# A change to a kernel

A Trainium2 kernel in Tile for eight cores. Each change is traced through the code before it is run; then its result is given, and at the end why.

## The inputs

From the reference program:

~~~python
kernel_name = 'mk_seq_postln_d2_jaxref_r4_5e042b'
~~~

The reference program's inputs, by name, type and shape, before any split over the cores:

~~~text
L0_attn_x: bfloat16 [8, 512, 256]
L0_attn_Wq: bfloat16 [256, 256]
L0_attn_bq: bfloat16 [256]
L0_attn_Wk: bfloat16 [256, 256]
L0_attn_bk: bfloat16 [256]
L0_attn_Wv: bfloat16 [256, 256]
L0_attn_bv: bfloat16 [256]
L0_attn_Wo: bfloat16 [256, 256]
L0_attn_bo: bfloat16 [256]
L0_attn_gamma: bfloat16 [256]
L0_attn_beta: bfloat16 [256]
L0_ffn_weight: bfloat16 [256, 256]
L1_attn_Wq: bfloat16 [256, 256]
L1_attn_Wkv: bfloat16 [128, 256]
L1_attn_Wproj: bfloat16 [256, 256]
L1_ffn_q_w: bfloat16 [1024, 256]
L1_ffn_k_w: bfloat16 [1024, 256]
L1_ffn_v_w: bfloat16 [64, 256, 128]
L1_ffn_o_w: bfloat16 [64, 128, 256]
L1_ffn_sel_v_w: bfloat16 [64, 256]
L1_ffn_sel_o_w: bfloat16 [64, 256]
L1_ffn_route_scale: bfloat16 [1]
~~~

## The kernel

This version passes the check below. Parts that the changes do not touch are left out, as marked.

~~~python
import heapq
import math
from contextlib import ExitStack as _Stack
import ml_dtypes
import numpy as np
from concourse import mybir
BF = mybir.dt.bfloat16
F32 = mybir.dt.float32
ALU = mybir.AluOpType
ACT = mybir.ActivationFunctionType
AX = mybir.AxisListType
NT = 4
CORES = ("core_a", "core_b", "hbm")
def input_shard_spec():
    return {"L0_attn_x": (CORES, None, None)}
def _const_tables():
    ident = np.eye(128, dtype=np.float32)
    p = np.arange(128)
    masks = (p[:, None] // 16 == np.arange(8)[None, :]).astype(np.float32)
    theta = 1.0 / 10000.0 ** (np.arange(0, 16, 2, dtype=np.float32) / 16)
    fr = np.arange(512, dtype=np.float32)[:, None] * theta[None, :]
    cos = np.concatenate([np.cos(fr), np.cos(fr)], axis=1)
    sin = np.concatenate([-np.sin(fr), np.sin(fr)], axis=1)
    cs = np.concatenate([cos, sin], axis=1).reshape(NT, 128, 32).transpose(1, 0, 2).reshape(128, NT * 32)
    return np.concatenate([ident, masks, cs], axis=1).astype(ml_dtypes.bfloat16)
class _Plan:
    def __init__(self):
        self.free = {}
        self.begin(0.0)
    def begin(self, t):
        self.cur, self.end, self.last, self.top = t, {}, None, t
    def op(self, eng, dur):
        t = self.cur + (0.15 if self.last not in (None, eng) else 0.0)
        t = max(t, self.free.get(eng, 0.0)) + dur
        self.free[eng] = self.end[eng] = self.cur = t
        self.last = eng
        self.top = max(self.top, t)
class _Eng:
    def __init__(self, plan, eng, name):
        self._p, self._e, self._n = plan, eng, name
        self._rows = 128
    def _cost(self, m, a, k):
        aps = [v for v in list(a) + list(k.values()) if hasattr(v, "shape") and hasattr(v, "dtype")]
        out = k.get("out", a[0] if a else None)
        n = math.prod(out.shape[1:])
        if self._n == "T":
            rows = k["lhsT"].shape[0] if "lhsT" in k else 128
            extra = 0.108 if rows != self._rows else 0.0
            self._rows = rows
            return extra + max((0.45 if self._p.cur < 65 else 0.56) * n / 1000, 0.03)
        if self._n == "S":
            return (0.26 if hasattr(k.get("bias"), "shape") and hasattr(k.get("scale"), "shape") else 0.06) + 0.833 * n / 1000
        if self._n == "G":
            return 0.15 + 0.85 * n / 1000
        if m == "reciprocal":
            return 0.05 + 0.0066 * n
        if m in ("bn_stats", "tensor_reduce"):
            n = max(math.prod(v.shape[1:]) for v in aps)
        return 0.065 + (1.04 if any(v.dtype == F32 and math.prod(v.shape[1:]) > 8 for v in aps) else 0.52) * n / 1000
    def __getattr__(self, m):
        f = getattr(self._e, m)
        def call(*a, **k):
            self._p.op(self._n, self._cost(m, a, k))
            return f(*a, **k)
        return call
def kernel(tc, ins, outs):
    nc = tc.nc
    out = outs[0]
    ins = {k: v[tuple(slice(None) for _ in v.shape)] for k, v in ins.items()}
    consts_np = _const_tables()
    consts_d = nc.inline_tensor(consts_np, name="ktab")
    bad = _emit(tc, ins, out, consts_d, consts_np.shape[1], False)
    with tc.If(bad != 0):
        _emit(tc, ins, out, consts_d, consts_np.shape[1], True)
def _emit(tc, ins, out, consts_d, n_consts, safe):
    nc = tc.nc
    plan = _Plan()
    V, S, G, T = (_Eng(plan, e, n) for e, n in ((nc.vector, "V"), (nc.scalar, "S"), (nc.gpsimd, "G"), (nc.tensor, "T")))
    Y, SQ, GQ = nc.sync, nc.scalar, nc.gpsimd
    with (
        tc.sbuf_pool(name="persist", bufs=1) as pp,
        tc.sbuf_pool(name="work", bufs=2) as wp,
        tc.tile_pool(name="dscr", bufs=1, space=_dram()) as dp,
# ... lines 84 to 86 left out
        tc.tile_pool(name="psc", bufs=3, space=_psum()) as psc,
        tc.tile_pool(name="pmm", bufs=3, space=_psum()) as pmm,
        tc.tile_pool(name="poa", bufs=2, space=_psum()) as poa,
    ):
        e2 = stk2.enter_context(tc.tile_pool(name="mid", bufs=1))
        ep = stk.enter_context(tc.tile_pool(name="early", bufs=1))
        tok = {"mm": [0.0] * 3, "sc": [0.0] * 3, "p0": [0.0] * 5, "p0s": [0.0] * 4, "qz": [0.0] * (1 if safe else 2), "p1": [0.0] * 6, "acc": [0.0] * 2, "xg": [0.0] * 2, "wc0": [0.0] * 2, "wc1": [0.0] * 4}
        def take(r):
            t = min(tok[r]) if tok[r] else plan.cur
            if tok[r]:
                tok[r].remove(t)
            else:
                owed[r] = owed.get(r, 0) + 1
            plan.cur = max(plan.cur, t)
        owed = {}
        def give(r, n=1):
            for _ in range(n):
                if owed.get(r):
                    owed[r] -= 1
                else:
                    tok[r].append(plan.cur)
        def avail(r, n=1):
            while len(tok[r]) < n or sorted(tok[r])[n - 1] > plan.cur + 0.3:
                yield max(0.25, sorted(tok[r])[n - 1] - plan.cur) if len(tok[r]) >= n else 0.25
        def mm():
            take("mm")
            return pmm.tile([128, 512], F32, tag="mm", name="mm")
        def mmb():
            take("mm")
            return pmm.tile([128, 1024], BF, tag="mm", name="mmb")
        x_sb = ep.tile([128, NT, 256], BF, name="x_sb")
        Y.dma_start(out=x_sb[:], in_=ins["L0_attn_x"][0].rearrange("(n p) d -> p n d", p=128))
        consts = pp.tile([128, n_consts], BF, name="consts")
        SQ.dma_start(out=consts[:], in_=consts_d[:, :])
# ... lines 121 to 123 left out
        def wload(name, eng, pool=None, tag=None):
            w = ins[name]
            kw = dict(tag=tag, bufs=2) if tag else {}
            t = (pool or ep).tile([128, w.shape[0] // 128, w.shape[1]], BF, name=name + "_sb", **kw)
            eng.dma_start(out=t[:], in_=w.rearrange("(k p) n -> p k n", p=128))
            return t
        wq0 = wload("L0_attn_Wq", Y)
        wk0 = wload("L0_attn_Wk", SQ)
        wv0 = wload("L0_attn_Wv", Y)
        with nc.allow_non_contiguous_dma(reason="small bias columns"):
            bq = ep.tile([128, 2, 1], BF, name="bq")
            Y.dma_start(out=bq[:], in_=ins["L0_attn_bq"].rearrange("(k p o) -> p k o", p=128, o=1))
            bk = ep.tile([128, 2, 1], BF, name="bk")
            Y.dma_start(out=bk[:], in_=ins["L0_attn_bk"].rearrange("(k p o) -> p k o", p=128, o=1))
        rows = ep.tile([128, 4, 256], BF, name="rows")
        G.memset(rows[:, 1, :], 0.0)
        GQ.dma_start(out=rows[0:1, 1, :], in_=ins["L0_attn_bo"].unsqueeze(0))
        bo_row = rows[:, 1, :]
        for j, nm in ((0, "L0_attn_bv"), (2, "L0_attn_gamma"), (3, "L0_attn_beta")):
            GQ.dma_start(out=rows[:, j, :], in_=ins[nm].unsqueeze(0).to_broadcast([128, 256]))
        bv_b, _, gam_b, bet_b = (rows[:, j, :] for j in range(4))
        rs_b = pp.tile([128, 1], BF, name="rs_b")
        GQ.dma_start(out=rs_b[:], in_=ins["L1_ffn_route_scale"].unsqueeze(0).to_broadcast([128, 1]))
        wo0 = wload("L0_attn_Wo", Y)
        wt_n = wload("L0_ffn_weight", SQ)
        wq1_n = wload("L1_attn_Wq", Y)
        wkv1_n = wload("L1_attn_Wkv", SQ)
        wp1_n = wload("L1_attn_Wproj", Y)
        sel_n = ep.tile([128, 256], BF, name="sel_n")
        Y.dma_start(out=sel_n[0:64, :], in_=ins["L1_ffn_sel_v_w"][:, :])
        Y.dma_start(out=sel_n[64:128, :], in_=ins["L1_ffn_sel_o_w"][:, :])
        qw_n = wload("L1_ffn_q_w", Y, wp, "xg")
        kw_n = wload("L1_ffn_k_w", Y, wp, "xg")
        vw = pp.tile([128, 64, 2, 128], BF, name="vw")
        vsrc = ins["L1_ffn_v_w"].rearrange("e (k p) n -> p e k n", p=128)
        for h in range(8):
            Y.dma_start(out=vw[:, 8 * h:8 * h + 8], in_=vsrc[:, 8 * h:8 * h + 8])
        SQ.preload_act_table_set("natural_log_exp_and_others")
        eps_t = pp.tile([128, 1], F32, name="eps_t")
        G.memset(eps_t[:], 1e-5)
        one_t = pp.tile([128, 1], F32, name="one_t")
        G.memset(one_t[:], 1.0)
        ones = pp.tile([128, 128], F32, name="ones")
        G.memset(ones[:], 1.0)
        ones_b = pp.tile([128, 128], BF, name="ones_b")
        G.memset(ones_b[:], 1.0)
        def tpose(dst_slices, src_slices, evac):
            n = len(src_slices)
            ps = mmb()
            for j, s in enumerate(src_slices):
                T.transpose(ps[:, 128 * j:128 * j + 128], s, ident)
            yield 0.0
            evac(dst_slices, ps[:, 0:128 * n])
            give("mm")
        def vcopy(o, i):
            V.tensor_copy(o, i)
        def scopy(o, i):
            S.copy(o, i)
        rden_all = pp.tile([128, NT, 40], F32, name="rden_all")
        hm = wp.tile([128, 8, 128], BF, tag="gb", bufs=2, name="hm")
        G.tensor_copy(hm[:], hmask.unsqueeze(2).to_broadcast([128, 8, 128]))
        xT = ep.tile([128, 2, 512], BF, name="xT")
# ... lines 186 to 188 left out
        xb = ep.tile([128, NT, 256], F32, name="xb")
        q0T = ep.tile([128, 2, 512], BF, name="q0T")
        k0T = ep.tile([128, 2, 512], BF, name="k0T")
        v0 = ep.tile([128, NT, 16, 17], BF, name="v0")
# ... lines 193 to 204 left out
        flags = set()
        def need(f):
            while f not in flags:
                yield 0.5
        def g_v0():
            for n in range(NT):
                yield from avail("mm")
                ps = mm()
                for k in range(2):
                    T.matmul(ps[:, 0:256], lhsT=xT[:, k, 128 * n:128 * n + 128], rhs=wv0[:, k, :], start=k == 0, stop=k == 1)
                yield 0.0
                V.tensor_tensor(out=v0[:, n, :, 0:16], in0=ps[:, 0:256].rearrange("p (h d) -> p h d", h=16),
                                in1=bv_b.rearrange("p (h d) -> p h d", h=16), op=ALU.add)
                give("mm")
                flags.add(("v0", n))
                yield 0.1
        def g_xb():
            for n in range(NT):
                G.tensor_tensor(out=xb[:, n], in0=x_sb[:, n], in1=bet_b, op=ALU.add)
                flags.add(("xb", n))
                yield 0.1
        ternT = e2.tile([128, 2, 256], BF, name="ternT")
        wqkv1T = e2.tile([128, 2, 384], BF, name="wqkv1T")
        wp1T = e2.tile([128, 2, 256], BF, name="wp1T")
        selT = e2.tile([128, 2, 128], BF, name="selT")
        qwT = e2.tile([128, 2, 1024], BF, name="qwT")
        kwT = e2.tile([128, 2, 1024], BF, name="kwT")
        tsc = pp.tile([128, 3], F32, name="tsc")
        def g_tern():
            wabs = ep.tile([128, 512], BF, tag="tneg", name="wabs")
            asum = ep.tile([128, 1], F32, name="asum")
# ... lines 236 to 246 left out
            tern = ep.tile([128, 2, 256], BF, name="tern")
            tneg = ep.tile([128, 2, 256], BF, tag="tneg", name="tneg")
# ... lines 249 to 252 left out
            for c in range(2):
                yield from avail("mm")
                yield from tpose(ternT[:, c, :], [tern[:, r, 128 * c:128 * c + 128] for r in range(2)], vcopy)
                yield 0.1
            flags.add("tern")
        def g_w1():
            for c in range(2):
                yield from avail("mm")
                yield from tpose(wqkv1T[:, c, :], [wq1_n[:, 0, 128 * c:128 * c + 128], wq1_n[:, 1, 128 * c:128 * c + 128],
                                        wkv1_n[:, 0, 128 * c:128 * c + 128]], vcopy)
                yield 0.1
            for c in range(2):
                yield from avail("mm")
                yield from tpose(wp1T[:, c, :], [wp1_n[:, r, 128 * c:128 * c + 128] for r in range(2)], vcopy)
                yield 0.1
            yield from avail("mm")
            yield from tpose(selT[:].rearrange("p c n -> p (c n)"), [sel_n[:, 0:128], sel_n[:, 128:256]], vcopy)
            flags.add("w1")
            yield 0.1
        def g_wqk():
            for dst, src in ((kwT, kw_n), (qwT, qw_n)):
                for c in range(2):
                    for r0 in (0, 4):
                        yield from avail("mm")
                        yield from tpose(dst[:, c, 128 * r0:128 * r0 + 512],
                              [src[:, r, 128 * c:128 * c + 128] for r in range(r0, r0 + 4)], vcopy)
                        yield 0.1
            flags.add("wqk")
        def ln_stats(src, sl):
            st = wp.tile([128, 6], F32, tag="st" + sl, bufs=2, name="st")
            V.bn_stats(st[:], src)
            mv = wp.tile([128, 2], F32, tag="mv" + sl, bufs=2, name="mv")
            V.bn_aggr(mv[:], st[:])
            rstd = wp.tile([128, 1], F32, tag="rstd" + sl, bufs=2, name="rstd")
            yield 0.0
            S.activation(rstd[:], mv[:, 1:2], ACT.Ln, bias=eps_t[:])
            S.activation(rstd[:], rstd[:], ACT.Exp, scale=-0.5)
            yield 0.0
            return mv, rstd
        def ln_apply(dst, src, mv, rstd):
            V.tensor_scalar(out=dst, in0=src, scalar1=mv[:, 0:1], scalar2=rstd[:], op0=ALU.subtract, op1=ALU.mult)
        def ln_apply_act(dst, src, mv, rstd, sl):
            nb = wp.tile([128, 1], F32, tag="nb" + sl, bufs=2, name="nb")
            V.tensor_scalar(out=nb[:], in0=mv[:, 0:1], scalar1=rstd[:], scalar2=-1.0, op0=ALU.mult, op1=ALU.mult)
            yield 0.0
            S.activation(dst, src, ACT.Identity, scale=rstd[:], bias=nb[:])
        def tr_tok(src, tag):
            t = wp.tile([128, 2, 128], BF, tag=tag, bufs=1, name=tag)
            yield from avail("mm")
            yield from tpose(t[:].rearrange("p c n -> p (c n)"), [src[:, 0:128], src[:, 128:256]], vcopy)
            return t
        k1T = e2.tile([128, NT, 128], BF, name="k1T")
        v1 = e2.tile([128, NT, 4, 17], BF, name="v1")
        G.memset(v1[:, :, :, 16:17], 1.0)
        qpad = [e2.tile([128, 4, 4, 32], BF, name=f"qpad{i}") for i in range(2)]
        kpad = [e2.tile([128, 4, 32], BF, name=f"kpad{i}") for i in range(2)]
# ... lines 309 to 311 left out
        x3 = pp.tile([128, NT, 256], F32, name="x3")
        x3T = pp.tile([128, 2, 512], BF, name="x3T")
        qfT = pp.tile([128, 8, 512], BF, name="qfT")
        kfT = pp.tile([128, 8, 512], BF, name="kfT")
        vf = pp.tile([128, NT, 8, 129], BF, name="vf")
        G.memset(vf[:, :, :, 128:129], 1.0)
        gT = pp.tile([128, 512], BF, name="gT")
        god = dp.tile([NT, 128, 128], BF, name="god")
        OFF = [0.0, 0.1, 0.2, 0.3]
        def one_hot(h):
            return ident[:, h:h + 1].to_broadcast([128, 128])
        def negmax(nm, col, blocks, lhsT, masks):
            yield from avail("mm")
            ps = mm()
            w = 0
            for blk in blocks:
                T.matmul(ps[:, w:w + blk.shape[-1]], lhsT=lhsT, rhs=blk, start=True, stop=True)
                w += blk.shape[-1]
            yield 0.0
            sS = wp.tile([128, 512], F32, tag="sS", bufs=1, name="sS")
            V.tensor_copy(sS[:, 0:w], ps[:, 0:w])
            give("mm")
            for n, (pat, base, cm) in masks:
                G.affine_select(out=sS[:, n:n + 128], in_=sS[:, n:n + 128], pattern=[[pat, 128]], compare_op=ALU.is_ge,
                                fill=-3e38, base=base, channel_multiplier=cm)
            mx = wp.tile([128, 1], F32, tag="mx", bufs=2, name="mx")
            V.tensor_reduce(out=mx[:], in_=sS[:, 0:w], axis=AX.X, op=ALU.max)
            V.tensor_scalar(out=nm[:, col:col + 1], in0=mx[:], scalar1=-1.0, scalar2=None, op0=ALU.mult)
            yield 0.0
        def nm_tile(tag):
            nm = wp.tile([128, 128], BF, tag="nm" + tag, bufs=1, name="nm")
            G.memset(nm[:], 0.0)
            return nm
        def nm_transpose(nm, dst):
            yield from avail("mm")
            yield from tpose(dst, [nm[:]], vcopy)
        def g_exp0(i, j, p0, sc, cnt):
            S.activation(p0[:, j].rearrange("p h t -> p (h t)"), sc[:], ACT.Exp, scale=0.25)
            give("sc")
            if j == i:
                yield 0.0
                G.affine_select(out=p0[:, j], in_=p0[:, j], pattern=[[0, 4], [1, 128]], compare_op=ALU.is_ge,
                                fill=0.0, base=0, channel_multiplier=-1)
                yield 0.0
                cnt[0] += 1
        def g_exp1(i, j, jj, p1, sc, cnt):
            S.activation(p1[:, jj].rearrange("p r t -> p (r t)"), sc[:], ACT.Exp, scale=0.25)
            give("sc")
            yield 0.0
            if j == i:
                pat, base, cm = [[0, 4], [1, 128]], 0, -1
            else:
                pat, base, cm = [[0, 4], [-1, 128]], -1, 1
            G.affine_select(out=p1[:, jj], in_=p1[:, jj], pattern=pat, compare_op=ALU.is_ge, fill=0.0, base=base,
                            channel_multiplier=cm)
            yield 0.0
            cnt[0] += 1
        slots = [0, 1, 2, 3]
        VOFF = 0.4
        def g_main(i):
            nk = i + 1
            p0s, cnt, off = {}, [0], OFF[i]
            if i:
                yield from need(("p0", i - 1))
            yield from avail("qz")
            take("qz")
            qz = ep.tile([128, 16, 128], BF, tag="qz", bufs=1 if safe else 2, name="qz")
            for c in range(2):
                V.tensor_tensor(out=qz[:, 8 * c:8 * c + 8, :], in0=q0T[:, c, 128 * i:128 * i + 128].unsqueeze(1).to_broadcast([128, 8, 128]),
                                in1=hm[:], op=ALU.mult)
                yield 0.0
            if safe:
                nm = nm_tile("0")
                for h in range(16):
                    yield from negmax(nm, h, [k0T[:, h // 8, 0:128 * nk]], qz[:, h, :], [(128 * i, (-1, 0, 1))])
                nmT = wp.tile([128, 128], BF, tag="nmT0", bufs=1, name="nmT")
                yield from nm_transpose(nm, nmT[:])
            pt = "p0" if i > 1 else "p0s"
            for hg in range(4):
                yield from avail(pt)
                take(pt)
                p0 = ep.tile([128, 4 if i > 1 else 2, 4, 128], BF, tag=pt, bufs=5 if i > 1 else 4, name="p0")
                p0s[hg] = p0
                for j in range(nk):
                    yield from avail("sc")
                    take("sc")
                    sc = psc.tile([128, 512], F32, tag="sc", name="sc")
                    T.matmul(sc[:], lhsT=k0T[:, hg // 2, 128 * j:128 * j + 128], rhs=qz[:, 4 * hg:4 * hg + 4, :], start=True, stop=not safe)
                    if safe:
                        for r in range(4):
                            T.matmul(sc[:, 128 * r:128 * r + 128], lhsT=one_hot(4 * hg + r), rhs=nmT[:], start=False, stop=r == 3)
                    push(plan.cur, off, g_exp0(i, j, p0, sc, cnt))
                    yield 0.0
            give("qz")
            flags.add(("p0", i))
            yield 0.1
            yield from need(("v0", i))
# ... lines 409 to 423 left out
            o = wp.tile([128, 16, 16], BF, tag="oo" + sl, bufs=1, name="o0")
# ... lines 425 to 437 left out
            y = wp.tile([128, 256], F32, tag="bf" + sl, bufs=1, name="y0")
# ... lines 439 to 442 left out
            pre = wp.tile([128, 256], F32, tag="pre" + sl, bufs=1, name="pre")
# ... lines 444 to 447 left out
            x1 = wp.tile([128, 256], BF, tag="xx" + sl, bufs=1, name="x1")
            ln_apply(x1[:], pre[:], mv, rstd)
            x1r = wp.tile([128, 256], F32, tag="xr" + sl, bufs=1, name="x1r")
# ... lines 451 to 461 left out
            pre = wp.tile([128, 256], F32, tag="pre" + sl, bufs=1, name="pre")
# ... lines 463 to 466 left out
            x2 = wp.tile([128, 256], BF, tag="xx" + sl, bufs=1, name="x2")
            ln_apply(x2[:], pre[:], mv, rstd)
            x2r = wp.tile([128, 256], F32, tag="xr" + sl, bufs=1, name="x2r")
# ... lines 470 to 481 left out
            sq = wp.tile([128, 20, 16], F32, tag="bf" + sl, bufs=1, name="sq")
            S.activation(sq[:], qk, ACT.Square)
            S.copy(v1[:, i, :, 0:16], ps[:, 320:384].rearrange("p (h d) -> p h d", d=16))
            ss = wp.tile([128, 20], F32, tag="ss" + sl, bufs=1, name="ss")
# ... lines 486 to 495 left out
            qn = wp.tile([128, 20, 16], BF, tag="ba" + sl, bufs=1, name="qn")
            V.tensor_tensor(out=qn[:], in0=qk, in1=ss[:].unsqueeze(2).to_broadcast([128, 20, 16]), op=ALU.mult)
            give("mm")
            ra = wp.tile([128, 20, 16], BF, tag="bb" + sl, bufs=1, name="ra")
            rb = wp.tile([128, 20, 16], BF, tag="bc" + sl, bufs=1, name="rb")
# ... lines 501 to 510 left out
            qT = wp.tile([128, 4, 128], BF, tag="bq" + sl, bufs=1, name="q1T")
# ... lines 512 to 528 left out
            if safe:
# ... lines 530 to 534 left out
                nmT1 = wp.tile([128, 128], BF, tag="nmT1", bufs=1, name="nmT1")
                yield from nm_transpose(nm, nmT1[:])
            for g in range(4):
                yield from avail("p1")
                take("p1")
                p1 = e2.tile([128, 2, 4, 128], BF, tag="p1", bufs=6, name="p1")
                p1s.append(p1)
                yield from avail("sc", nj)
                for jj, j in enumerate(js):
                    take("sc")
                    sc = psc.tile([128, 512], F32, tag="sc", name="sc")
# ... lines 546 to 568 left out
            o = wp.tile([128, 16, 16], BF, tag="oo" + sl, bufs=1, name="o1")
# ... lines 570 to 580 left out
            pre = wp.tile([128, 256], F32, tag="pre" + sl, bufs=1, name="pre")
# ... lines 582 to 585 left out
            x3b = wp.tile([128, 256], BF, tag="xx" + sl, bufs=1, name="x3b")
# ... lines 587 to 593 left out
            x3l = wp.tile([128, 256], BF, tag="oo" + sl, bufs=1, name="x3l")
# ... lines 595 to 606 left out
            lg = wp.tile([128, 16, 8], F32, tag="ba" + sl, bufs=1, name="lg")
            V.tensor_copy(lg[:].rearrange("p g e -> p (g e)"), ps[:, 0:128])
            pe = wp.tile([128, 16, 8], F32, tag="bb" + sl, bufs=1, name="pe")
# ... lines 610 to 614 left out
            m1 = wp.tile([128, 16], F32, tag="m1" + sl, bufs=1, name="m1")
            yield 0.0
            V.tensor_reduce(out=m1[:], in_=lg[:], axis=AX.X, op=ALU.max)
            eq = wp.tile([128, 16, 8], F32, tag="bf" + sl, bufs=1, name="eq")
            V.tensor_tensor(out=eq[:], in0=lg[:], in1=m1[:].unsqueeze(2).to_broadcast([128, 16, 8]), op=ALU.is_ge)
            l2 = wp.tile([128, 16, 8], F32, tag="bc" + sl, bufs=1, name="l2")
            V.scalar_tensor_tensor(out=l2[:], in0=eq[:], scalar=-3e38, in1=lg[:], op0=ALU.mult, op1=ALU.add)
            m2 = wp.tile([128, 16], F32, tag="m2" + sl, bufs=1, name="m2")
# ... lines 623 to 626 left out
            sm = wp.tile([128, 16], F32, tag="sm" + sl, bufs=1, name="sm")
# ... lines 628 to 631 left out
            gt = wp.tile([128, 16, 8], BF, tag="bq" + sl, bufs=1, name="gt")
# ... lines 633 to 637 left out
            yield 0.0
            V.tensor_copy(gT[:, ts], pst[:, 0:128])
            give("mm")
            slots.append(slot)
            Y.dma_start(out=god[i], in_=gT[:, ts])
            yield 0.1
            vq.append((plan.cur + 5.0, i))
            if not vbusy:
                vbusy.append(1)
                push(plan.cur + 5.0, VOFF, g_v())
            yield from need("wqk")
            for wT, dst in ((kwT, kfT), (qwT, qfT)):
                for h0 in (0, 4):
                    yield from avail("mm")
                    ps = mm()
                    for h in range(4):
                        for k in range(2):
                            T.matmul(ps[:, 128 * h:128 * h + 128], lhsT=wT[:, k, 128 * (h0 + h):128 * (h0 + h) + 128],
                                     rhs=x3T[:, k, ts], start=k == 0, stop=k == 1)
                    yield 0.0
                    S.copy(dst[:, h0:h0 + 4, ts], ps[:].rearrange("p (h t) -> p h t", h=4))
                    give("mm")
                    yield "T"
            mains.append(i)
            if len(mains) == NT:
                push(plan.cur, 0.0, g_att("a"))
                push(plan.cur + 0.5, 0.0, g_att("b"))
        mains, mstk = [], _Stack()
        vq, vbusy, vdone, parked = [], [], [], []
        def g_vmm(i, h, ps, xg):
            h4 = h % 4
            for e in range(8):
                for k in range(2):
                    T.matmul(ps[:, 128 * h4:128 * h4 + 128], lhsT=xg[:, k, e, :], rhs=vw[:, 8 * h + e, k, :],
                             start=e == 0 and k == 0, stop=e == 7 and k == 1)
            give("xg")
            if h4 < 3:
                return
            yield 0.0
            hh = h // 4
            S.copy(vf[:, i, hh * 4:hh * 4 + 4, 0:128], ps[:].rearrange("p (h d) -> p h d", h=4))
            give("acc")
            vdone.append(i)
            if len(vdone) == 2 * NT:
                mstk.close()
                for off, g in parked:
                    push(plan.cur, off, g)
            yield 0.0
        def g_v():
            while vq:
                t, i = vq.pop(0)
                if t > plan.cur:
                    yield t - plan.cur
                ts = slice(128 * i, 128 * i + 128)
                for hh in range(2):
                    yield from avail("acc")
                    take("acc")
                    ps = poa.tile([128, 512], F32, tag="acc", name="vacc")
                    for h4 in range(4):
                        h = hh * 4 + h4
                        if h % 2 == 0:
                            gb = wp.tile([128, 2, 8, 128], BF, tag="gb", bufs=2, name="gb")
                            Y.dma_start(out=gb[:].rearrange("p h e t -> p (h e t)"),
                                        in_=god[i, 8 * h:8 * h + 16, :].rearrange("e t -> (e t)").unsqueeze(0).to_broadcast([128, 2048]))
                        yield from avail("xg")
                        take("xg")
                        xg = wp.tile([128, 2, 8, 128], BF, tag="xg", bufs=2, name="xg")
                        for k in range(2):
                            V.tensor_tensor(out=xg[:, k], in0=x3T[:, k, ts].unsqueeze(1).to_broadcast([128, 8, 128]),
                                            in1=gb[:, h % 2], op=ALU.mult)
                            if k == 0:
                                yield 0.0
                        push(plan.cur + 0.1, 0.4, g_vmm(i, h, ps, xg))
                        yield 0.0
            vbusy.clear()
        heap = []
        seq = iter(range(10**9))
        early = [9]
        def push(t, off, g):
            heapq.heappush(heap, (t + off, next(seq), t, off, g))
        def run():
            while heap:
                _, _, t, off, g = heapq.heappop(heap)
                plan.begin(t)
                assert t < 5000.0, "emission order is stuck"
                try:
                    r = next(g)
                except StopIteration:
                    continue
                if r == "park":
                    if len(vdone) < 2 * NT:
                        parked.append((off, g))
                    else:
                        push(plan.cur, off, g)
                elif isinstance(r, str):
                    push(plan.end.get(r, plan.cur), off, g)
                else:
                    push(plan.top + max(r, 0.2), off, g)
        late = {}
        def left_early():
            early[0] -= 1
            if early[0]:
                return
            stk.close()
            late["lp"] = lp = ltk.enter_context(tc.tile_pool(name="late", bufs=1, reuse_waits="tile"))
            late["mine"] = lp.tile([128, NT, 256], BF, name="mine")
            late["ow"] = ow = lp.tile([128, 64, 256], BF, name="ow")
            osrc = ins["L1_ffn_o_w"].rearrange("e p d -> p e d")
            def g_ow():
                for h in range(8):
                    Y.dma_start(out=ow[:, 8 * h:8 * h + 8], in_=osrc[:, 8 * h:8 * h + 8])
                    yield 4.0
            push(plan.cur, 0.0, g_ow())
        def early_chain(g):
            yield from g
            left_early()
        heads = [(qh, h) for qh in range(2) for h in range(8)]
        oacc, wctx = {}, {}
        oq, obusy = [], []
        def g_att(w):
            lp = late["lp"]
            while heads:
                qh, h = heads.pop(0)
                qs = slice(256 * qh, 256 * qh + 256)
                gb = lp.tile([128, 2, 8, 128], BF, tag="gbo" + w, name="gbo")
                Y.dma_start(out=gb[:].rearrange("p n e t -> p n (e t)"),
                            in_=god[2 * qh:2 * qh + 2, 64 + 8 * h:72 + 8 * h, :].rearrange("n e t -> n (e t)").unsqueeze(0).to_broadcast([128, 2, 1024]))
                pf = lp.tile([128, NT, 256], BF, tag="pf" + w, name="pf")
                if safe:
                    nmTf = wp.tile([128, 256], BF, tag="nmTf" + w, bufs=1, name="nmTf")
                    for q in range(2):
                        nm = nm_tile("f" + w)
                        yield from negmax(nm, h, [kfT[:, h, :]], qfT[:, h, 256 * qh + 128 * q:256 * qh + 128 * q + 128], [])
                        yield from nm_transpose(nm, nmTf[:, 128 * q:128 * q + 128])
                for j2 in range(2):
                    yield from avail("sc")
                    take("sc")
                    sc = psc.tile([128, 2, 256], F32, tag="sc", name="sc")
                    for j in range(2):
                        T.matmul(sc[:, j, :], lhsT=kfT[:, h, 128 * (2 * j2 + j):128 * (2 * j2 + j) + 128],
                                 rhs=qfT[:, h, qs], start=True, stop=not safe)
                        if safe:
                            T.matmul(sc[:, j, :], lhsT=one_hot(h), rhs=nmTf[:], start=False, stop=True)
                    yield 0.0
                    S.activation(pf[:, 2 * j2:2 * j2 + 2, :], sc[:], ACT.Exp, scale=1.0 / math.sqrt(128.0))
                    give("sc")
                    yield "T" if j2 == 0 else 0.1
                yield "park"
                yield from avail("mm")
                av = mm()
                for q in range(2):
                    for j in range(NT):
                        T.matmul(av[:, 129 * q:129 * q + 129], lhsT=pf[:, j, 128 * q:128 * q + 128], rhs=vf[:, j, h, :],
                                 start=j == 0, stop=j == NT - 1)
                yield 0.1
                avv = av[:, 0:258].rearrange("p (q d) -> p q d", q=2)
                rd = rden_all[:, 2 * qh:2 * qh + 2, 32 + h:33 + h]
                V.reciprocal(rd, avv[:, :, 128:129])
                ctx = wp.tile([128, 2, 128], BF, tag="ctx" + w, bufs=1, name="ctx")
                V.tensor_tensor(out=ctx[:], in0=avv[:, :, 0:128], in1=rd.to_broadcast([128, 2, 128]), op=ALU.mult)
                give("mm")
                ndone.append(h)
                if len(ndone) == 16 and not safe:
                    push(plan.cur + 0.2, 1.0, g_flag())
                yield 0.1
                yield from avail("mm")
# ... lines 804 to 807 left out
                ctxT = wp.tile([128, 256], BF, tag="ctxT" + w, bufs=1, name="ctxT")
                S.copy(ctxT[:], pst[:, 0:256])
                give("mm")
                yield 0.1
                for q in range(2):
                    yield from avail(f"wc{q}")
                    take(f"wc{q}")
                    wc = lp.tile([128, 8, 128], BF, tag=f"wc{q}", bufs=(2, 4)[q], name="wc")
                    cq = slice(128 * q, 128 * q + 128)
                    V.tensor_tensor(out=wc[:], in0=ctxT[:, cq].unsqueeze(1).to_broadcast([128, 8, 128]), in1=gb[:, q], op=ALU.mult)
                    wctx[2 * qh + q, h] = wc
                    lag = 0 if q == 0 or qh == 0 else 2
                    if h >= lag:
                        oq.append((2 * qh + q, h - lag))
                    if h == 7:
                        oq.extend((2 * qh + q, hh) for hh in range(8 - lag, 8))
                    if not obusy:
                        obusy.append(1)
                        push(plan.cur + 0.1, 0.3, g_o())
                yield 0.1
        def g_o():
            ow = late["ow"]
            while oq:
                i, h = oq.pop(0)
                if i not in oacc:
                    yield from avail("acc")
                    take("acc")
                    oacc[i] = poa.tile([128, 512], F32, tag="acc", name="oacc")
                ps = oacc[i][:, 0:256]
                for e in range(8):
                    T.matmul(ps, lhsT=wctx[i, h][:, e, :], rhs=ow[:, 8 * h + e, :],
                             start=h == 0 and e == 0, stop=h == 7 and e == 7)
                give(f"wc{i % 2}")
                if h == 7:
                    push(plan.cur + 0.1, -1.0, g_out(i))
                yield 0.0
            obusy.clear()
        ndone, flag = [], []
        def g_flag():
            rall = rden_all[:].rearrange("p n k -> p (n k)")
            ok = wp.tile([128, NT * 40], F32, tag="okf", bufs=1, name="okf")
            V.tensor_scalar(out=ok[:], in0=rall, scalar1=1e-30, scalar2=None, op0=ALU.is_ge)
            V.scalar_tensor_tensor(out=ok[:], in0=rall, scalar=1e30, in1=ok[:], op0=ALU.is_le, op1=ALU.mult)
            okp = wp.tile([128, 1], F32, tag="okp", bufs=1, name="okp")
            V.tensor_reduce(out=okp[:], in_=ok[:], axis=AX.X, op=ALU.min)
            yield 0.0
            oka = wp.tile([128, 8, 1], F32, tag="oka", bufs=1, name="oka")
# ... lines 855 to 863 left out
            tot = wp.tile([128, 1], F32, tag="tot", bufs=1, name="tot")
            V.tensor_reduce(out=tot[:], in_=ps[:, 0:8], axis=AX.X, op=ALU.min)
            give("mm")
            badt = pp.tile([128, 1], mybir.dt.int32, name="badt")
            V.tensor_scalar(out=badt[:], in0=tot[:], scalar1=127.5, scalar2=None, op0=ALU.is_lt)
            flag.append(badt)
        def g_out(i):
            pre = wp.tile([128, 256], F32, tag="pre0", bufs=1, name="pre")
            V.tensor_tensor(out=pre[:], in0=oacc[i][:, 0:256], in1=x3[:, i, :], op=ALU.add)
            give("acc")
            mv, rstd = yield from ln_stats(pre[:], "0")
            mine = late["mine"]
            ln_apply(mine[:, i, :], pre[:], mv, rstd)
            yield 0.1
            ev = wp.tile([128, 8, 256], BF, tag="gb", bufs=2, name="ev")
            with tc.collective(replica_groups=[list(range(8))], shared_outs=[ev[:]], sems=1) as cc:
                (recv,) = cc.sems
                cc.remote_dma_broadcast_einops(ev[:], mine[:, i, :], remote_sem=recv, repeat="R p f -> S p R f")
                cc.wait_inc(recv, 16, acquire=[ev[:]])
            Y.dma_start(out=out[:, 128 * i:128 * i + 128, :].rearrange("r p d -> p r d"), in_=ev[:])
        def g_warm():
            scratch = poa.tile([128, 512], F32, tag="acc", name="scratch")
            while plan.cur < 60.0 and not vbusy:
                for _ in range(2):
                    T.matmul(scratch[:, 0:256], lhsT=ident, rhs=consts[:, 0:256], start=True, stop=True)
                yield 1.4
        plan.free.clear()
        for t, off, g in ((5.0, 0.0, early_chain(g_v0())), (7.0, 0.0, g_main(0)), (8.5, 0.3, early_chain(g_xb())), (8.0, 0.1, g_main(1)), (9.0, 0.1, early_chain(g_tern())),
                          (9.0, 0.2, g_main(2)), (12.0, 0.2, early_chain(g_w1())), (10.0, 0.3, g_main(3)), (20.0, 0.2, early_chain(g_wqk()))):
# ... lines 893 to 895 left out
        E = mybir.EngineType
# ... lines 897 to 901 left out
def _psum():
    from concourse import bass
    return bass.MemoryType.PSUM
def _dram():
    from concourse import bass
    return bass.MemoryType.DRAM
~~~

## The check

Each version is built for the chip and then run in the instruction-level simulator with its race detector on. The run must end, and the outputs must be finite and agree with the reference within bounds. A version can fail by a data race, a semaphore race, a deadlock, NaN or inf, wrong values, a read of memory that it has not written, or a refusal by the build. The simulator fills memory that was never written with NaN and refuses most reads of bytes that still belong to an earlier tile. Tile gives a tile its slot at its first write; tiles of one tag take their slots in the order in which the code first writes them, while other ready work may be reordered; a deadlock over slots is found when the kernel is built.

## Change 1, to the kernel above

~~~diff
--- before.py
+++ after.py
@@ -51,7 +51,7 @@
         if self._n == "S":
             return (0.26 if hasattr(k.get("bias"), "shape") and hasattr(k.get("scale"), "shape") else 0.06) + 0.833 * n / 1000
         if self._n == "G":
-            return 0.15 + 0.85 * n / 1000
+            return 0.15 + (1.9 if m == "tensor_tensor" else 0.85) * n / 1000
         if m == "reciprocal":
             return 0.05 + 0.0066 * n
         if m in ("bn_stats", "tensor_reduce"):
@@ -90,7 +90,7 @@
     ):
         e2 = stk2.enter_context(tc.tile_pool(name="mid", bufs=1))
         ep = stk.enter_context(tc.tile_pool(name="early", bufs=1))
-        tok = {"mm": [0.0] * 3, "sc": [0.0] * 3, "p0": [0.0] * 5, "p0s": [0.0] * 4, "qz": [0.0] * (1 if safe else 2), "p1": [0.0] * 6, "acc": [0.0] * 2, "xg": [0.0] * 2, "wc0": [0.0] * 2, "wc1": [0.0] * 4}
+        tok = {"mm": [0.0] * 3, "sc": [0.0] * 3, "p0": [0.0] * 5, "p0s": [0.0] * 4, "qz": [0.0] * (1 if safe else 2), "p1": [0.0] * 6, "acc": [0.0] * 2, "xg": [0.0] * 4, "wc0": [0.0] * 2, "wc1": [0.0] * 4}
         def take(r):
             t = min(tok[r]) if tok[r] else plan.cur
             if tok[r]:
@@ -152,8 +152,14 @@
         sel_n = ep.tile([128, 256], BF, name="sel_n")
         Y.dma_start(out=sel_n[0:64, :], in_=ins["L1_ffn_sel_v_w"][:, :])
         Y.dma_start(out=sel_n[64:128, :], in_=ins["L1_ffn_sel_o_w"][:, :])
-        qw_n = wload("L1_ffn_q_w", Y, wp, "xg")
-        kw_n = wload("L1_ffn_k_w", Y, wp, "xg")
+        def wload2(name):
+            w = ins[name].rearrange("(k p) n -> p k n", p=128)
+            ts = [wp.tile([128, 4, 256], BF, tag="xg", bufs=4, name=name + "_sb") for _ in range(2)]
+            for r in range(2):
+                Y.dma_start(out=ts[r][:], in_=w[:, 4 * r:4 * r + 4, :])
+            return ts
+        qw_n = wload2("L1_ffn_q_w")
+        kw_n = wload2("L1_ffn_k_w")
         vw = pp.tile([128, 64, 2, 128], BF, name="vw")
         vsrc = ins["L1_ffn_v_w"].rearrange("e (k p) n -> p e k n", p=128)
         for h in range(8):
@@ -275,7 +281,7 @@
                     for r0 in (0, 4):
                         yield from avail("mm")
                         yield from tpose(dst[:, c, 128 * r0:128 * r0 + 512],
-                              [src[:, r, 128 * c:128 * c + 128] for r in range(r0, r0 + 4)], vcopy)
+                              [src[r0 // 4][:, r, 128 * c:128 * c + 128] for r in range(4)], vcopy)
                         yield 0.1
             flags.add("wqk")
         def ln_stats(src, sl):
@@ -660,29 +666,38 @@
                     yield "T"
             mains.append(i)
             if len(mains) == NT:
+                hq.extend(heads)
+                push(plan.cur, 0.5, g_score())
                 push(plan.cur, 0.0, g_att("a"))
                 push(plan.cur + 0.5, 0.0, g_att("b"))
         mains, mstk = [], _Stack()
-        vq, vbusy, vdone, parked = [], [], [], []
-        def g_vmm(i, h, ps, xg):
-            h4 = h % 4
-            for e in range(8):
-                for k in range(2):
-                    T.matmul(ps[:, 128 * h4:128 * h4 + 128], lhsT=xg[:, k, e, :], rhs=vw[:, 8 * h + e, k, :],
+        vq, vbusy, vdone = [], [], []
+        def g_vmm(i, h, ps, xh, cnt):
+            for k in range(2):
+                for e in range(8):
+                    T.matmul(ps[:, 128 * (h % 4):128 * (h % 4) + 128], lhsT=xh[k][:, e, :], rhs=vw[:, 8 * h + e, k, :],
                              start=e == 0 and k == 0, stop=e == 7 and k == 1)
-            give("xg")
-            if h4 < 3:
+                give("xg")
+                if k == 0:
+                    yield 0.0
+            cnt[0] += 1
+            if cnt[0] < 4:
                 return
             yield 0.0
             hh = h // 4
             S.copy(vf[:, i, hh * 4:hh * 4 + 4, 0:128], ps[:].rearrange("p (h d) -> p h d", h=4))
             give("acc")
-            vdone.append(i)
+            vdone.append((i, hh))
             if len(vdone) == 2 * NT:
                 mstk.close()
-                for off, g in parked:
-                    push(plan.cur, off, g)
-            yield 0.0
+            yield 0.0
+        def g_xg(i, h, ps, xh, gb, eng, cnt):
+            for k in range(2):
+                eng.tensor_tensor(out=xh[k][:], in0=x3T[:, k, 128 * i:128 * i + 128].unsqueeze(1).to_broadcast([128, 8, 128]),
+                                  in1=gb[:, h % 2], op=ALU.mult)
+                if k == 0:
+                    yield 0.0
+            push(plan.cur + 0.1, VOFF, g_vmm(i, h, ps, xh, cnt))
         def g_v():
             while vq:
                 t, i = vq.pop(0)
@@ -693,21 +708,25 @@
                     yield from avail("acc")
                     take("acc")
                     ps = poa.tile([128, 512], F32, tag="acc", name="vacc")
-                    for h4 in range(4):
+                    cnt, gbs = [0], {}
+                    for h4 in (3, 0, 1, 2):
                         h = hh * 4 + h4
-                        if h % 2 == 0:
-                            gb = wp.tile([128, 2, 8, 128], BF, tag="gb", bufs=2, name="gb")
+                        if h // 2 not in gbs:
+                            gbs[h // 2] = gb = wp.tile([128, 2, 8, 128], BF, tag="gb", bufs=2, name="gb")
+                            h0 = h - h % 2
                             Y.dma_start(out=gb[:].rearrange("p h e t -> p (h e t)"),
-                                        in_=god[i, 8 * h:8 * h + 16, :].rearrange("e t -> (e t)").unsqueeze(0).to_broadcast([128, 2048]))
-                        yield from avail("xg")
-                        take("xg")
-                        xg = wp.tile([128, 2, 8, 128], BF, tag="xg", bufs=2, name="xg")
+                                        in_=god[i, 8 * h0:8 * h0 + 16, :].rearrange("e t -> (e t)").unsqueeze(0).to_broadcast([128, 2048]))
+                        eng = G if h4 == 3 else V
+                        yield from avail("xg", 2)
+                        xh = []
                         for k in range(2):
-                            V.tensor_tensor(out=xg[:, k], in0=x3T[:, k, ts].unsqueeze(1).to_broadcast([128, 8, 128]),
-                                            in1=gb[:, h % 2], op=ALU.mult)
-                            if k == 0:
-                                yield 0.0
-                        push(plan.cur + 0.1, 0.4, g_vmm(i, h, ps, xg))
+                            take("xg")
+                            xh.append(wp.tile([128, 8, 128], BF, tag="xg", bufs=4, name="xg"))
+                        args = (i, h, ps, xh, gbs[h // 2], eng, cnt)
+                        if h4 == 3:
+                            push(plan.cur, 0.0, g_xg(*args))
+                        else:
+                            yield from g_xg(*args)
                         yield 0.0
             vbusy.clear()
         heap = []
@@ -724,12 +743,7 @@
                     r = next(g)
                 except StopIteration:
                     continue
-                if r == "park":
-                    if len(vdone) < 2 * NT:
-                        parked.append((off, g))
-                    else:
-                        push(plan.cur, off, g)
-                elif isinstance(r, str):
+                if isinstance(r, str):
                     push(plan.end.get(r, plan.cur), off, g)
                 else:
                     push(plan.top + max(r, 0.2), off, g)
@@ -754,19 +768,16 @@
         heads = [(qh, h) for qh in range(2) for h in range(8)]
         oacc, wctx = {}, {}
         oq, obusy = [], []
-        def g_att(w):
-            lp = late["lp"]
-            while heads:
-                qh, h = heads.pop(0)
+        def g_score():
+            for qh, h in heads:
                 qs = slice(256 * qh, 256 * qh + 256)
-                gb = lp.tile([128, 2, 8, 128], BF, tag="gbo" + w, name="gbo")
-                Y.dma_start(out=gb[:].rearrange("p n e t -> p n (e t)"),
-                            in_=god[2 * qh:2 * qh + 2, 64 + 8 * h:72 + 8 * h, :].rearrange("n e t -> n (e t)").unsqueeze(0).to_broadcast([128, 2, 1024]))
-                pf = lp.tile([128, NT, 256], BF, tag="pf" + w, name="pf")
+                yield from avail("p1")
+                take("p1")
+                pf = e2.tile([128, NT, 256], BF, tag="p1", bufs=6, name="pf")
                 if safe:
-                    nmTf = wp.tile([128, 256], BF, tag="nmTf" + w, bufs=1, name="nmTf")
+                    nmTf = wp.tile([128, 256], BF, tag="nmTf", bufs=1, name="nmTf")
                     for q in range(2):
-                        nm = nm_tile("f" + w)
+                        nm = nm_tile("f")
                         yield from negmax(nm, h, [kfT[:, h, :]], qfT[:, h, 256 * qh + 128 * q:256 * qh + 128 * q + 128], [])
                         yield from nm_transpose(nm, nmTf[:, 128 * q:128 * q + 128])
                 for j2 in range(2):
@@ -778,17 +789,33 @@
                                  rhs=qfT[:, h, qs], start=True, stop=not safe)
                         if safe:
                             T.matmul(sc[:, j, :], lhsT=one_hot(h), rhs=nmTf[:], start=False, stop=True)
+                    push(plan.cur, 0.5, g_expf(pf, j2, sc, (qh, h)))
                     yield 0.0
-                    S.activation(pf[:, 2 * j2:2 * j2 + 2, :], sc[:], ACT.Exp, scale=1.0 / math.sqrt(128.0))
-                    give("sc")
-                    yield "T" if j2 == 0 else 0.1
-                yield "park"
+        def g_expf(pf, j2, sc, key):
+            S.activation(pf[:, 2 * j2:2 * j2 + 2, :], sc[:], ACT.Exp, scale=1.0 / math.sqrt(128.0))
+            give("sc")
+            yield 0.0
+            if j2 == 1:
+                pfs[key] = pf
+        pfs, hq = {}, []
+        def g_att(w):
+            lp = late["lp"]
+            while hq:
+                qh, h = hq.pop(0)
+                gb = lp.tile([128, 2, 8, 128], BF, tag="gbo" + w, name="gbo")
+                Y.dma_start(out=gb[:].rearrange("p n e t -> p n (e t)"),
+                            in_=god[2 * qh:2 * qh + 2, 64 + 8 * h:72 + 8 * h, :].rearrange("n e t -> n (e t)").unsqueeze(0).to_broadcast([128, 2, 1024]))
+                yield 0.0
+                while (qh, h) not in pfs or sum(x == h // 4 for _, x in vdone) < NT:
+                    yield 0.3
+                pf = pfs[qh, h]
                 yield from avail("mm")
                 av = mm()
                 for q in range(2):
                     for j in range(NT):
                         T.matmul(av[:, 129 * q:129 * q + 129], lhsT=pf[:, j, 128 * q:128 * q + 128], rhs=vf[:, j, h, :],
                                  start=j == 0, stop=j == NT - 1)
+                give("p1")
                 yield 0.1
                 avv = av[:, 0:258].rearrange("p (q d) -> p q d", q=2)
                 rd = rden_all[:, 2 * qh:2 * qh + 2, 32 + h:33 + h]
~~~

### Trace

1. The hunks, in order.
 - Cost model: a G `tensor_tensor` is priced at 1.9 per 1000 elements.
 - `tok["xg"]`: 2 to 4 tokens.
 - `wload2`: each of q_w and k_w becomes two `[128, 4, 256]` tiles of tag "xg", `bufs=4`.
 - `g_wqk`: indexes `src[r0 // 4][:, r]`.
 - End of `g_main`: fills `hq` and pushes `g_score`.
 - `g_vmm`: k loop outside e, a `give("xg")` and a yield after k=0, counter `cnt`, and `vdone` entries `(i, hh)`.
 - `g_xg` is new and takes an engine argument.
 - `g_v`: head order `(3, 0, 1, 2)`, `gbs` by head pair, head 3 on G as a separate generator.
 - `run`: the "park" branch goes.
 - `g_att` splits into `g_score`, `g_expf` and `g_att`; `pf` moves from the late pool to e2 tag "p1", 6 slots.

2. Is the xg space and indexing right? The old tag held 2 x 4096 = 8192 B per partition; the new one holds 4 x 2048 = 8192 B. Weight row r0=4, r=3 reads tile 1, row 3, which is global row 7. `w[:, 4:8, :]` wrote it. Both halves are written by DMA before `g_wqk` is emitted, so this closes.

3. Can `pf` sit in a p1 slot? p1 is 2*4*128 = 1024 bf16 elements; `pf` is 4*256 = 1024. Both are 2048 B. `g_score` takes a p1 token per head and `g_att` gives it after the last `av` matmul, so six are in hand at most, matching `bufs=6`. The reads of p1 inside `g_main` and the give of its tokens there, and whatever is entered on `mstk`, are in left-out lines, so nothing is concluded from them.

4. Does `g_att` read `pf` or `vf` too early in code order? `pfs[key] = pf` is set after the j2=1 exp is emitted, and the j2=0 exp of that head was pushed earlier. The loop also requires `sum(x == h // 4 for _, x in vdone) < NT` to be false, so the four token blocks' `S.copy` into that half of `vf` have been emitted. Tile orders the rest. Removing "park" loses no wait for these reads.

5. Is the G multiply legal? `xh[k]`, `x3T` and `gb` are all SBUF bf16 and no operand is PSUM. The Trainium skill bars GPSIMD from PSUM. It closes.

6. Do the gb slots suffice? Within one hh, h=3 writes the tile for heads 2 and 3, h=0 writes the tile for heads 0 and 1, and h=2 reuses the first. Two tiles are live in two slots. The tag also holds `hm`, which the four `qz` builds read. In the safe branch `hm` may still be live when `g_v` starts, and the second gb would then wait for it. Does the last `qz` wait on `g_v`? It needs the previous block's scores, through sc, mm and qz slots, and none of those waits for gb or xh. No cycle follows from the printed lines.

7. Can xg tokens jam? Heads 3 and 0 take all four. Head 1 needs two, which head 0's `g_vmm` gives back after its own matmuls. Head 3 already has its tokens in hand and its G work needs gb and slots for its two xg tiles. Progress holds.

8. PSUM bank of `ps`: `[128, 512]` F32 is 2048 B, exactly one bank, and four heads use columns `128 * (h % 4)`. Each head has `start=e == 0 and k == 0`. The PSUM page of the Trainium skill says a first matmul clears the written bits of the whole 2 KiB bank in the quadrants it writes, and that a matmul without it overwrites where the bit is clear. A group that starts in the same bank and quadrants therefore damages one that is still open there. Before, all 16 matmuls of a head were emitted without a yield, so groups were closed one at a time. Now `if k == 0: yield 0.0` leaves a group open. Can another head's start fall inside?

9. Run the emitter for one hh from time 0, with engines otherwise idle. Let A be head 3, B head 0, C head 1.
 - A on G: each op costs 0.15 + 1.9*1.024 = 2.10. The first ends at 2.1, the second runs 2.3 to 4.4, and `g_vmm` of A is pushed with t=4.5.
 - B on V: each op costs about 0.60, running 0.2 to 0.8 and 1.0 to 1.6; `g_vmm` has t=1.7. Its k=0 takes 8*0.058 = 0.46 and ends at 2.16; k=1 runs 2.36 to 2.82. It gives tokens at 2.16 and 2.82.
 - C: `avail("xg", 2)` passes near 2.55, because 2.82 is within 0.3, and `take` moves the time to 2.82. The V ops end near 3.42 and 4.22; `g_vmm` has t=4.32.
 - C's k=0 runs 4.32 to 4.78 and resumes at t=4.98. All `g_vmm` share `VOFF`, so t decides the order: C k=0 at 4.32, A k=0 at 4.5, C k=1 at 4.98.

 So A's start matmul is emitted between the halves of C's group.

10. What does the bank then hold? C's eight k=0 matmuls set bits on columns 128:256. A's first matmul, `start=True` on columns 384:512, clears the bits of the whole bank and all four quadrants. C's k=1, e=0 matmul has `start=False`, finds the bit clear and overwrites; e=1 to 7 then add. C's k=0 half of the contraction, 128 of 256 input features, is lost. Does anything prevent this in the build? The columns are disjoint, no semaphore separates groups on one engine, and TensorE runs matmuls in issue order. The interleaved issue is what executes.

11. Is the 0.18 margin in step 9 fragile? The window for a foreign start is C's t up to t + 0.66, and the estimate depends on V, G and PE load. There are eight (i, hh) banks, each with the G head finishing at an unrelated time amid V heads. PE backlog lengthens the window, since the resume time is `plan.top + 0.2`. At least one hit is very likely, and the idle case hits already. Token waits do not serialise A against C, because each holds its own two slots.

12. Does the loss reach the output? The bad columns go through `S.copy(vf[...])` into `av`, then `ctx`, `wc`, `oacc` and the final norm. All are finite, and the denominators come from the ones column, so the flag does not catch it. One head's values lose half their sum for 128 tokens, and every query that attends to them shifts.

13. Weighing: the slots, shapes, engines and ordering checked above close on the printed lines. The open accumulation groups in one bank are met in the nominal emission order, and on a chip they give finite wrong sums with no race or stall. The forecast is wrong values; the remaining doubt is whether the actual timing avoids the overlap in every bank, or whether a left-out pool close matters first.

Verdict before the run: it gives wrong values (chance of passing: 13 in 100).

### Result

The version deadlocked.

~~~text
concourse.bass_interp.DeadlockException: Deadlock detected!
Tile gb_4975 (needed by I-4976, InstDMACopy from kernel.py::717) is waiting for a slot of tag 'gb' (without tag= or offset=, a tile's tag is its name) of pool 'work' (bufs=2); all of that tag's slots are held by gb_4970, hm_3457.
If the tiles on a line above must be live at the same time, raise bufs= for their tag or give some of them another tag.
Core 0, ins I-4979, InstTensorTensor from kernel.py::64 deadlocked waiting for instruction I-4976, InstDMACopy from kernel.py::717 to complete in instruction I-4979
Core 0, ins I-4988, InstTensorCopy from kernel.py::64 deadlocked waiting for instruction I-4979, InstTensorTensor from kernel.py::64 to start in instruction I-4988
Core 0, ins I-4989, InstTensorScalarAffineSelect from kernel.py::64 deadlocked waiting for instruction I-4988, InstTensorCopy from kernel.py::64 to complete in instruction I-4989
Core 0, ins I-4997, InstTens
~~~

## Trying a fix

`gb_4975`, filled by DMA I-4976, needs a 'gb' slot, but `gb_4970` and `hm_3457` hold both. I-4979 waits for that DMA; it is most likely head 0's V multiply. TensorCopy I-4988 must follow I-4979's start, and AffineSelect I-4989 waits for the copy: `negmax` in the safe branch. Later blocks' `qz` builds read `hm` and sit behind I-4979 on V, so `hm` is never released. Step 6 missed this engine order. The head order `(3, 0, 1, 2)` set it off by requesting the second gb at the second head, formerly the third. `g_v` must follow block 3's `qz` emission; a flag costs no SBUF, unlike another tag. The xg tiles shared with the q and k weights need the same order after `g_wqk`. Steps 8 and 9 hold too: `g_vmm`'s mid-group yield is to go.

~~~diff
--- before.py
+++ after.py
@@ -387,4 +387,5 @@
                                 in1=hm[:], op=ALU.mult)
                 yield 0.0
+            flags.add(("qz", i))
             if safe:
                 nm = nm_tile("0")
@@ -679,6 +680,4 @@
                              start=e == 0 and k == 0, stop=e == 7 and k == 1)
                 give("xg")
-                if k == 0:
-                    yield 0.0
             cnt[0] += 1
             if cnt[0] < 4:
@@ -700,4 +699,6 @@
             push(plan.cur + 0.1, VOFF, g_vmm(i, h, ps, xh, cnt))
         def g_v():
+            yield from need(("qz", NT - 1))
+            yield from need("wqk")
             while vq:
                 t, i = vq.pop(0)
~~~

All reads of `hm` and of the weight tiles now precede the first gb and xg requests of `g_v`, and neither awaited producer needs `g_v`, so both waits end. No SBUF is added. Each head's sixteen matmuls are emitted together, so no foreign start clears an open group. Remaining risks are the changed emission times, especially head 3's G multiply still holding its gb in the safe branch, and pool closings in left-out lines. A pass is more likely than not. Chance of passing: 72 in 100.

The patched version stopped with an error in the simulator.

~~~text
concourse.bass_interp.WorkerFailure: Worker process crashed during simulation: 1 (exit code 1), 2 (exit code 1), 3 (exit code 1), 4 (exit code 1), 5 (exit code 1), 6 (exit code 1), 7 (exit code 1), 8 (exit code 1)
Worker 1 raised RuntimeError: I-2572: start=False matmul into oacc_2571 outside an open accumulation group in that PSUM bank (none started, already stopped, or the data belongs to another group): missing start=True?
(The other workers' errors are in this exception's `raised`, and on stderr.)
~~~

### A second try, on top of the first

The first cause held: the slot deadlock is gone, and a fault it hid now shows. I-2572, the instruction right after tile `oacc_2571`, writes that tile with `start=False`. `g_o` sets `start` only for h == 0 and e == 0, so the first entry it took for that block had another h. Workers "a" and "b" hold neighbouring heads and append to `oq` as each finishes. Change 1 lets each poll `pfs` and `vdone` by itself every 0.3; a condition that turns true between their polls lets the later head pass first, and the mm and wc waits can swap them too. The lag entries and h == 7 also assume head order, and could index an absent `wctx`. One repair is to order the appends; a turn counter around the wc loop does so after every wait that can swap heads.

~~~diff
--- before.py
+++ after.py
@@ -799,5 +799,5 @@
             if j2 == 1:
                 pfs[key] = pf
-        pfs, hq = {}, []
+        pfs, hq, turn = {}, [], [0]
         def g_att(w):
             lp = late["lp"]
@@ -838,4 +838,6 @@
                 give("mm")
                 yield 0.1
+                while turn[0] != 8 * qh + h:
+                    yield 0.3
                 for q in range(2):
                     yield from avail(f"wc{q}")
@@ -853,4 +855,5 @@
                         obusy.append(1)
                         push(plan.cur + 0.1, 0.3, g_o())
+                turn[0] += 1
                 yield 0.1
         def g_o():
~~~

Entries for each block now reach `oq` as h = 0 to 7, so the first matmul starts the group and the last stops it. A waiting worker has already given back its mm and p1 tokens and holds only its own gbo and ctxT tiles, so the earlier head can proceed. No space is added. What remains is a third hidden fault, in the two acc slots shared with `g_v` or in left-out pool closings; a pass is likely. Chance of passing: 82 in 100.

The patched version passed the check.

The pass bears out both cycles' repairs together; the patched version was not run on a chip. It cures the faults for the check. It gives up overlap: all of `g_v` waits, though one gb slot was free earlier. The wait on "wqk" and the removed yield were not tested alone. "after every wait that can swap heads" is false: `yield from avail(f"wc{q}")` comes after the turn test, and is ordered because `turn[0]` rises only after the loop.

## Why change 1 failed

Two gb slots and in-order V work decide the deadlock; both come from the code and the message. Before the change, heads ran 0, 1, 2, 3: the second gb tile was not asked for until head 2, and one slot could rotate beside `hm`.

The second fault is one of order among generators. A block's `oacc` group opens only at h == 0 and stops at h == 7, so `oq` must receive each block's head 0 first and its head 7 last. `yield "park"` had helped to keep this: parked workers were pushed again together, in their stored order, once `vdone` was full. After that only the emission times kept the heads in order. Separate polling loops do not give even that common start.

On a chip. The build stops while the instructions are being ordered, so no program exists and nothing reaches a chip.

The trace in hindsight. Step 6 went wrong. It counted "Two tiles are live in two slots", added that `hm` shares the tag, then closed with "none of those waits for gb or xh". It looked only at data and token waits. A `qz` build issued on V behind a multiply that waits for gb waits for gb too. Printed lines showed the rest: `bufs=1 if safe else 2` for qz, sixteen `negmax` calls per block, and `g_v` pushed by the first block to store its gates in `god`, with no condition on block 3. Step 7's "Progress holds" was false too: it asked only about xg tokens, while head 0's multiply also needs a gb slot.

Step 4 asked whether dropping "park" loses a wait for reads of `pf` and `vf`. It did not ask what else "park" kept: the order in which the two workers reach `oq`. The second run stopped on heads out of order. That the separate polls swapped them is inferred, since the message does not name the wait, and the mm and wc waits could swap them too.

The fault of steps 8 to 11, `if k == 0: yield 0.0` inside an open accumulation group, is likely real, but no run showed it: the build stopped first, and both tries ran without that yield. Step 13 repeated the error of step 6 when it said that the slots and ordering "close on the printed lines".

To carry over. When a reordering makes two tiles of a tag live at once, count every other tile in that tag, and check whether its last reader sits behind the waiting work on the same in-order engine, in each emitted branch. When a shared wait becomes separate polling, check which order it kept.
